# A change to a kernel

A Trainium2 kernel in raw Bass. Each change is traced through the code before it is run; then its result is given, and at the end why.

## The inputs

From the reference program:

~~~python
kernel_name = 'mk_xattn_ffn_d1_seqx_r4_ad5c67'
~~~

The reference program's inputs, by name, type and shape:

~~~text
x: float32 [16, 256, 256]
ctx_1024: float32 [16, 256, 256]
L0_xattn_Wq: float32 [256, 256]
L0_xattn_bq: float32 [256]
L0_xattn_Wk: float32 [256, 256]
L0_xattn_bk: float32 [256]
L0_xattn_Wv: float32 [256, 256]
L0_xattn_bv: float32 [256]
L0_xattn_Wo: float32 [256, 256]
L0_xattn_bo: float32 [256]
L0_ffn_clip_x: float32 [1]
L0_ffn_clip_down: float32 [1]
L0_ffn_w_gate: float32 [704, 256]
L0_ffn_w_up: float32 [704, 256]
L0_ffn_w_down: float32 [256, 704]
~~~

## The kernel

This version passes the check below. Parts that the changes do not touch are left out, as marked.

~~~python
from contextlib import ExitStack
import concourse.bass as bass
from concourse import mybir
FP32, BF16 = mybir.dt.float32, mybir.dt.bfloat16
ACT, ALU, AX = mybir.ActivationFunctionType, mybir.AluOpType, mybir.AxisListType
RMAX = bass.bass_isa.ReduceOp.max
P = 128
NB, N, C = 16, 256, 256
H, D = 16, 16
I = 704
IB = (I + P - 1) // P
IP = IB * P
I_LAST = I - (IB - 1) * P
KC = C // P
NT = N // P
W = NT * C
# ... lines 17 to 24 left out
QMAX = 127.0
MAGIC = 12582912.0
STEPS = NB + 4
LOOP_FROM, LOOP_TO = 4, NB - 2
class Batch:
    def __init__(self, i, off):
        self.i, self.off = i, off
        self.parity = off % 2
        self.active = i is not None or 0 <= off < NB
    def num(self, per, k=0):
        return per * self.off + k if self.i is None else self.i * (2 * per) + (per * self.off + k)
    def turn(self, per, k=0):
        return per * (self.off // 2) + k if self.i is None else self.i * per + (per * (self.off // 2) + k)
def wait(eng, sem, value):
    if isinstance(value, int) and value <= 0:
# ... lines 40 to 46 stand in the diff
        step(i, 1)
# ... lines 48 to 54 stand in the diff
        def sb(name, shape, dt):
            return es.enter_context(nc.sbuf_tensor(name, shape, dt))
        def sem(name):
            return es.enter_context(nc.semaphore(name))
# ... lines 59 to 74 left out
        v_sb = [carve(W) for _ in range(2)]
        x_sb = [tiles(carve(W)) for _ in range(2)]
        c_sb = [tiles(carve(W)) for _ in range(2)]
        xhat = tiles(carve(W))
        xT = tiles(carve(KC * N))
        cT = tiles(carve(KC * N))
        q_f, k_f = carve(KC * N), carve(KC * N)
        rest = carve(KC * N)
        q_p = carve(3 * KC * N // 2).bitcast(BF16).rearrange("p (r t) -> p r t", r=3)
        k_p = carve(3 * KC * N // 2).bitcast(BF16).rearrange("p (r t) -> p r t", r=3)
        oT = carve(4 * N).rearrange("p (g t) -> p g t", g=4)
        on = tiles(carve(W))
        attT = tiles(carve(KC * N))
        y_sb = tiles(carve(W))
        x2 = sb("x2", [P, NB * W], FP32)
# ... lines 90 to 92 left out
        def stage(words):
            a = yT[:, at[0]:at[0] + words]
            at[0] += words
            assert at[0] <= KC * TOK
            return a
# ... lines 98 to 108 stand in the diff
        diag = sb("diag", [P, KC, P], FP32)
        magic = sb("magic", [P, 1], FP32)
        minus_half = sb("minus_half", [P, NT], FP32)
        eps = sb("eps", [P, NT], FP32)
        zeros = sb("zeros", [P, NT, HALF], FP32)
        bq_c = sb("bq_c", [P, KC], FP32)
        bq4 = sb("bq4", [P, KC], FP32)
        bk_c = sb("bk_c", [P, KC], FP32)
        bv_r = sb("bv_r", [P, C], FP32)
        bo_r = sb("bo_r", [P, C], FP32)
        clips = sb("clips", [P, 2], FP32)
        clip_e = sb("clip_e", [P, 2], FP32)
        clip_s = sb("clip_s", [P, 2], FP32)
        w_max = sb("w_max", [P, 2 * IB + KC], FP32)
        w_scale = sb("w_scale", [P, 2 * IB + KC], FP32)
        w_inv = sb("w_inv", [P, 2 * IB + KC], FP32)
        d_row = sb("d_row", [P, C], FP32)
# ... lines 126 to 130 left out
        raw1 = sb("raw1", [P, NT, 6], FP32)
        mv1 = sb("mv1", [P, NT, 2], FP32)
        ve1 = sb("ve1", [P, NT], FP32)
        rstd1 = sb("rstd1", [P, NT], FP32)
        raw2 = sb("raw2", [P, NT, 6], FP32)
        mv2 = sb("mv2", [P, NT, 2], FP32)
        ve2 = sb("ve2", [P, NT], FP32)
        rstd2 = sb("rstd2", [P, NT], FP32)
        rec = sb("rec", [P, NT, H], FP32)
        y_max = sb("y_max", [P, NB], FP32)
# ... lines 141 to 155 left out
        bank = [es.enter_context(nc.psum_tensor(f"bank{n}", [P, 512], FP32)) for n in range(8)]
        S, ST, PV, M = bank[0:2], bank[2:4], bank[4:6], bank[6:8]
        q_dram = nc.dram_tensor("q_parts", [P, NB, 3, KC, N], BF16, kind="Internal").ap()
        k_dram = nc.dram_tensor("k_parts", [P, NB, 3, KC, N], BF16, kind="Internal").ap()
        x_v = x.rearrange("b (t p) c -> p b t c", p=P)
        c_v = ctxt.rearrange("b (t p) c -> p b t c", p=P)
        out_v = out.rearrange("b (t p) c -> p (b t) c", p=P)
# ... lines 163 to 171 stand in the diff
        xhat_done, xb_done = sem("xhat_done"), sem("xb_done")
        xT_done, xT_evac, cT_done, cT_evac = sem("xT_done"), sem("xT_evac"), sem("cT_done"), sem("cT_evac")
        q_done, q_evac, k_done, k_evac = sem("q_done"), sem("q_evac"), sem("k_done"), sem("k_evac")
        v_done, v_evac, vp_done = sem("v_done"), sem("v_evac"), sem("vp_done")
        q_part, q_split, k_part, k_split = sem("q_part"), sem("q_split"), sem("k_part"), sem("k_split")
        qk_written = sem("qk_written")
        stack_loaded = [[sem(f"stack_loaded{p}{n}") for n in range(2)] for p in range(2)]
        s_done, max_done = sem("s_done"), sem("max_done")
        m_hi, m_split, mT_done, m_evac = sem("m_hi"), sem("m_split"), sem("mT_done"), sem("m_evac")
        m_placed = [[sem(f"m_placed{p}{n}") for n in range(2)] for p in range(2)]
        st_done, exp_done, pv_done, oT_evac = sem("st_done"), sem("exp_done"), sem("pv_done"), sem("oT_evac")
        oTt_done, rec_done, on_done = sem("oTt_done"), sem("rec_done"), sem("on_done")
        att_done, att_evac, wo_done, x2_done = sem("att_done"), sem("att_evac"), sem("wo_done"), sem("x2_done")
        ln2_raw, ln2_mv, ln2_var, ln2_rstd = sem("ln2_raw"), sem("ln2_mv"), sem("ln2_var"), sem("ln2_rstd")
        y_done, y_maxed, yT_done, yT_evac = sem("y_done"), sem("y_maxed"), sem("yT_done"), sem("yT_evac")
# ... lines 187 to 191 left out
        out_written = [sem(f"out_written{n}") for n in range(2)]
# ... lines 193 to 195 left out
        def _(sp):
            for w, dst in zip(W_NAMES, nat):
                sp.dma_start(dst, w.rearrange("(m p) c -> p m c", p=P)).then_inc(attn_w_loaded, 16)
            def load_x(b):
                wait(sp, xhat_done, b.num(1, -1))
# ... lines 201 to 206 stand in the diff
            load_x(Batch(None, 0))
            sp.dma_start(bq_c[:, :], bq.rearrange("(m p) -> p m", p=P), allow_slow_non_contiguous=True).then_inc(consts_loaded, 16)
            sp.dma_start(bk_c[:, :], bk.rearrange("(m p) -> p m", p=P), allow_slow_non_contiguous=True).then_inc(consts_loaded, 16)
            sp.dma_start(bv_r[:, :], bv.partition_broadcast(P)).then_inc(consts_loaded, 16)
            sp.dma_start(bo_r[:, :], bo.partition_broadcast(P)).then_inc(consts_loaded, 16)
            sp.dma_start(clips[:, 0:1], clip_x.partition_broadcast(P)).then_inc(consts_loaded, 16)
            sp.dma_start(clips[:, 1:2], clip_down.partition_broadcast(P)).then_inc(consts_loaded, 16)
# ... lines 214 to 227 left out
            def parts_written(b):
                wait(sp, qk_written, b.num(32, 32))
            def place_max(b, half, loads_next=None):
                wait(sp, m_evac, b.num(2, half + 1))
                hs = slice(HALF * half, HALF * half + HALF)
                for part in range(2):
                    r = SPLIT_ROWS + part
                    if part and loads_next:
                        parts_written(loads_next)
                    sp.dma_start(QS[b.parity][r:r + 1, hs, :],
# ... lines 238 to 247 stand in the diff
                    parts_written(L)
                if L.active:
                    wait(sp, st_done, L.num(H, HALF - 2 * H))
                    load_stack(L, 0)
                if A.active:
                    wait(sp, q_split, A.num(1, 1))
                    sp.dma_start(q_dram[:, bass.ds(A.num(1), 1), :, :, :].rearrange("p o r m t -> p (o r) (m t)"), q_p)\
                        .then_inc(qk_written, 16)
# ... lines 256 to 276 left out
        def _(pool):
# ... lines 278 to 290 left out
            def split_max(b, half):
# ... lines 292 to 294 left out
                pool.tensor_tensor(m_hl[half][:, :, 0:HALF], m, zeros[:, :, :], ALU.add).then_inc(m_hi, 1)
# ... lines 296 to 298 left out
            def rstd(b, mv_done, mv, ve, var_done, out_, last_use, done):
                wait(pool, mv_done, b.num(1, 1))
                pool.tensor_tensor(ve[:, :], mv[:, :, 1], eps[:, :], ALU.add).then_inc(var_done, 1)
                pool.wait_ge(var_done, b.num(1, 1))
# ... lines 303 to 325 stand in the diff
                    for t in range(NT):
                        last = pool.tensor_tensor(VP[B.parity][:, t, :, 0:D],
                                                  v_sb[B.parity][:, t * C:t * C + C].rearrange("p (h d) -> p h d", h=H),
                                                  bv_r[:, :].rearrange("p (h d) -> p h d", h=H), ALU.add)
                    last.then_inc(vp_done, 1)
                if A.active:
# ... lines 332 to 337 stand in the diff
                    rstd(D_, ln2_mv, mv2, ve2, ln2_var, rstd2, y_done, ln2_rstd)
            run_steps(pool, step)
            for n in range(2):
# ... lines 341 to 351 left out
        def _(act):
            def evac_weights(w):
                act.wait_ge(wt_transposed, w + 1)
                nc.scalar.activation(WT[:, w, :, :].rearrange("p k c -> p (k c)"), bank[w][:, :], ACT.Copy)\
                    .then_inc(wt_copied, 1)
            for w in range(4):
                evac_weights(w)
            act.wait_ge(consts_loaded, 96)
# ... lines 360 to 412 stand in the diff
            def quant_y(c):
                wait(act, yu_ready, c.num(1))
                nc.scalar.activation(y_t[:, :].rearrange("p (k t) -> p k t", k=KC), yT_v[:, :, bass.ds(c.num(CH), CH)],
                                     ACT.Identity, scale=a_inv[0][:, :], bias=magic[:, :]).then_inc(yt_ready, 1)
            def gate_chunk(i, u, more):
# ... lines 418 to 420 left out
                for b in range(IB):
# ... lines 422 to 424 left out
                    nc.scalar.activation(silu[n % 2], bank[2 * (n % 4)][:, :], ACT.Silu,
                                         scale=gu_scale[:, b:b + 1]).then_inc(silu_done, 1)
# ... lines 427 to 448 left out
        def _(dve):
            own = [0]
            def own_step(ins):
# ... lines 452 to 506 stand in the diff
                last.then_inc(raw_done, 1)
            def aggregate(raw, mv, mv_done):
                for t in range(NT):
                    last = nc.vector.bn_aggr(mv[:, t, :], raw[:, t, :])
                last.then_inc(mv_done, 1)
            def normalise(dst, src, mv, rs):
                for t in range(NT):
                    last = nc.vector.tensor_scalar(dst[:, t, :], src[:, t, :], mv[:, t, 0:1], rs[:, t:t + 1],
# ... lines 515 to 532 stand in the diff
                            wait(dve, m_split, B.num(2, -2))
                        dve.wait_ge(s_done, B.num(H, h + 1))
# ... lines 535 to 584 stand in the diff
                dve.wait_ge(all_reduced, n + 1)
                own_step(nc.vector.tensor_scalar(a_scale[n][:, :], g_max[n][:, :], clip_s[:, n:n + 1], 1.0 / QMAX,
                                                 ALU.mult, ALU.mult))
            dve.wait_ge(y_maxed, NB)
            activation_scale(0, y_max[:, :])
            nc.vector.tensor_scalar(gu_scale[:, :], w_scale[:, 0:2 * IB], a_scale[0][:, :], None, ALU.mult)
            nc.vector.reciprocal(a_inv[0][:, :], a_scale[0][:, :]).then_inc(scale_ready, 1)
# ... lines 592 to 657 left out
        def _(pe):
            pe.wait_ge(idents_ready, 2)
            pe.wait_ge(attn_w_loaded, 64)
            for w in range(4):
                for m in range(KC):
                    for k in range(KC):
# ... lines 664 to 711 stand in the diff
                if g % 2 == 0:
                    wait(pe, oT_evac, b.num(2, half - 1))
                if g == 0:
                    pe.wait_ge(vp_done, b.num(1, 1))
                pe.wait_ge(exp_done, b.num(H, 4 * g + 4))
                for t in range(NT):
                    for j in range(4):
                        h = 4 * g + j
                        last = nc.tensor.matmul(PV[half][32 * j:32 * j + 32, (g % 2) * N:(g % 2) * N + N],
                                                VP[b.parity][:, t, h, :], PT[h % PT_RING][:, t * N:t * N + N],
                                                start=(t == 0), stop=(t == NT - 1), skip_group_check=True)
# ... lines 723 to 734 stand in the diff
                            pe.wait_ge(stack_loaded[B.parity][h // HALF], B.turn(192, 192))
                        wait(pe, max_done, B.num(H, h - 1))
                        q, k = QS[B.parity], KS[B.parity]
                        for t in range(NT):
# ... lines 739 to 741 left out
                    if C_.active:
                        if h % HALF == 0:
                            pe.wait_ge(m_placed[C_.parity][h // HALF], C_.turn(32, 32))
                        wait(pe, exp_done, C_.num(H, h - 1))
                        q, k = QS[C_.parity], KS[C_.parity]
                        for t in range(NT):
# ... lines 748 to 818 stand in the diff
                c = Batch(i, u)
                pe.wait_ge(yq_ready, c.num(1, 1))
                for b in range(IB):
# ... lines 822 to 868 left out
~~~

## The check

Each version is built for the chip and then run in the instruction-level simulator with its race detector on. The run must end, and the outputs must be finite and agree with the reference within bounds. A version can fail by a data race, a semaphore race, a deadlock, NaN or inf, wrong values, a read of memory that it has not written, or a refusal by the build. The simulator fills memory that was never written with NaN and refuses most reads of bytes that still belong to an earlier tile.

## Change 1, to the kernel above

~~~diff
--- before.py
+++ after.py
@@ -40,7 +40,7 @@
         return
     eng.wait_ge(sem, value)
 def run_steps(eng, step):
-    for s in range(LOOP_FROM):
+    for s in range(-1, LOOP_FROM):
         step(None, s)
     with eng.Fori(LOOP_FROM // 2, LOOP_TO // 2) as i:
         step(i, 0)
@@ -48,7 +48,7 @@
     for s in range(LOOP_TO, STEPS):
         step(None, s)
 def stages(i, s):
-    return [Batch(i, s - lag) for lag in range(5)]
+    return [Batch(i, s - lag) for lag in range(-1, 5)]
 def build(nc, x, ctxt, wq, bq, wk, bk, wv, bv, wo, bo, clip_x, clip_down, w_gate, w_up, w_down, out):
     es = ExitStack()
     with es:
@@ -98,11 +98,13 @@
         nat = [stage(KC * C).rearrange("p (m c) -> p m c", m=KC) for _ in range(4)]
         gu_nat = [stage(IB * C).rearrange("p (m c) -> p m c", m=IB) for _ in range(2)]
         d_nat = stage(KC * IP).rearrange("p (m c) -> p m c", m=KC)
-        quant = stage(IB * C)
+        spare = NB * W - 2 * IB * C - 3 * IB * C // 2
+        quant = [x2[:, spare + n * IB * C:spare + (n + 1) * IB * C] for n in range(2)] + [stage(IB * C)]
+        spare += 2 * IB * C
+        n_int = [x2[:, spare + n * IB * C // 2:spare + (n + 1) * IB * C // 2].bitcast(BF16) for n in range(3)]
         WT = sb("WT", [P, 4, KC, C], FP32)
         gu_int = [sb(f"gu_int{n}", [P, KC, IP], BF16) for n in range(2)]
         d_int = sb("d_int", [P, IB, C], BF16)
-        n_int = sb("n_int", [P, IB * C], BF16)
         ident = sb("ident", [P, P], FP32)
         ident16 = sb("ident16", [P, P], BF16)
         ones = sb("ones", [P, P], FP32)
@@ -163,9 +165,10 @@
         attn_w_loaded, ffn_w_loaded, consts_loaded = sem("attn_w_loaded"), sem("ffn_w_loaded"), sem("consts_loaded")
         zeroed, idents_ready, clip_exp = sem("zeroed"), sem("idents_ready"), sem("clip_exp")
         vec_step = sem("vec_step")
+        w_inv_ready, w_rounded = sem("w_inv_ready"), sem("w_rounded")
         int_ready, int_transposed, int_copied = sem("int_ready"), sem("int_transposed"), sem("int_copied")
         wt_transposed, wt_copied = sem("wt_transposed"), sem("wt_copied")
-        diag_ready, d_row_done, setup_done, bq_ready = sem("diag_ready"), sem("d_row_done"), sem("setup_done"), sem("bq_ready")
+        diag_ready, d_row_done, bq_ready = sem("diag_ready"), sem("d_row_done"), sem("bq_ready")
         x_loaded = [sem(f"x_loaded{n}") for n in range(2)]
         c_loaded = [sem(f"c_loaded{n}") for n in range(2)]
         ln1_raw, ln1_mv, ln1_var, ln1_rstd = sem("ln1_raw"), sem("ln1_mv"), sem("ln1_var"), sem("ln1_rstd")
@@ -201,6 +204,7 @@
                 wait(sp, xb_done, b.num(1, -1))
                 sp.dma_start(x_sb[b.parity], x_v[:, bass.ds(b.num(1), 1), :, :].rearrange("p o t c -> p (o t) c"))\
                     .then_inc(x_loaded[b.parity], 16)
+            def load_c(b):
                 wait(sp, cT_done, b.num(1, -1))
                 sp.dma_start(c_sb[b.parity], c_v[:, bass.ds(b.num(1), 1), :, :].rearrange("p o t c -> p (o t) c"))\
                     .then_inc(c_loaded[b.parity], 16)
@@ -238,10 +242,12 @@
                                  m_row[b.parity][half][HALF * part:HALF * part + HALF, :])\
                         .then_inc(m_placed[b.parity][half], 16)
             def step(i, s):
-                A, L, B, C_, _ = stages(i, s)
-                ahead = Batch(i, s + 1)
+                N_, A, L, B, C_, _ = stages(i, s)
+                ahead = Batch(i, s + 2)
                 if ahead.active:
                     load_x(ahead)
+                if N_.active:
+                    load_c(N_)
                 if C_.active:
                     place_max(C_, 1, L if L.active else None)
                 elif L.active:
@@ -303,23 +309,16 @@
                 wait(pool, last_use, b.num(1))
                 pool.tensor_tensor(out_[:, :], ve[:, :], minus_half[:, :], ALU.pow).then_inc(done, 1)
             def split3(b, evac, f, parts, part_done, split_done):
-                pool.wait_ge(evac, b.num(1, 1))
+                pool.wait_ge(evac, b.num(KC, KC))
                 pool.tensor_tensor(rest, f, parts[:, 0, :], ALU.subtract)
                 pool.tensor_tensor(parts[:, 1, :], f, parts[:, 0, :], ALU.subtract).then_inc(part_done, 1)
                 pool.wait_ge(part_done, b.num(1, 1))
                 pool.tensor_tensor(parts[:, 2, :], rest, parts[:, 1, :], ALU.subtract).then_inc(split_done, 1)
                 pool.wait_ge(split_done, b.num(1, 1))
             def step(i, s):
-                A, L, B, C_, D_ = stages(i, s)
+                N_, A, L, B, C_, D_ = stages(i, s)
                 if C_.active:
                     split_max(C_, 1)
-                if A.active:
-                    rstd(A, ln1_mv, mv1, ve1, ln1_var, rstd1, xhat_done, ln1_rstd)
-                    pool.wait_ge(x_loaded[A.parity], A.turn(16, 16))
-                    if i is None and s == 0:
-                        pool.wait_ge(consts_loaded, 96)
-                    pool.tensor_tensor(x2[:, bass.ds(A.num(W), W)].rearrange("p (t c) -> p t c", t=NT), x_sb[A.parity],
-                                       bo_r[:, :].unsqueeze(1).broadcast_to([P, NT, C]), ALU.add).then_inc(xb_done, 1)
                 if B.active:
                     pool.wait_ge(v_evac, B.num(1, 1))
                     wait(pool, pv_done, B.num(4, -4))
@@ -332,6 +331,13 @@
                     split3(A, q_evac, q_f, q_p, q_part, q_split)
                 if B.active:
                     split_max(B, 0)
+                if N_.active:
+                    if i is None and s == -1:
+                        pool.wait_ge(consts_loaded, 96)
+                    pool.wait_ge(x_loaded[N_.parity], N_.turn(16, 16))
+                    pool.tensor_tensor(x2[:, bass.ds(N_.num(W), W)].rearrange("p (t c) -> p t c", t=NT), x_sb[N_.parity],
+                                       bo_r[:, :].unsqueeze(1).broadcast_to([P, NT, C]), ALU.add).then_inc(xb_done, 1)
+                    rstd(N_, ln1_mv, mv1, ve1, ln1_var, rstd1, xhat_done, ln1_rstd)
                 if A.active:
                     split3(A, k_evac, k_f, k_p, k_part, k_split)
                 if D_.active:
@@ -360,53 +366,81 @@
             nc.scalar.activation(clip_e[:, :], clips[:, :], ACT.Exp, scale=-1.0).then_inc(clip_exp, 1)
             nc.scalar.activation(bq4[:, :], bq_c[:, :], ACT.Copy, scale=0.25).then_inc(bq_ready, 1)
             act.wait_ge(bq_ready, 1)
-            act.wait_ge(setup_done, 1)
+            def round_weights(n):
+                blocks = IB if n < 2 else KC
+                src = gu_nat[n] if n < 2 else d_nat
+                dst = quant[n].rearrange("p (m c) -> p m c", m=blocks)
+                act.wait_ge(w_inv_ready, n + 1)
+                for b in range(blocks):
+                    k = n * IB + b
+                    last = nc.scalar.activation(dst[:, b, :], src[:, b, :], ACT.Identity, scale=w_inv[:, k:k + 1],
+                                                bias=magic[:, :])
+                last.then_inc(w_rounded, 1)
+            def evac_ints():
+                act.wait_ge(int_transposed, 1)
+                for n in range(2):
+                    for k in range(KC):
+                        nc.scalar.activation(gu_int[n][:, k, :], bank[2 * n + k][:, :].bitcast(BF16)[:, 0:IP], ACT.Copy)
+                for k in range(2):
+                    nc.scalar.activation(d_int[:, 3 * k:3 * k + 3, :].rearrange("p b c -> p (b c)"),
+                                         bank[4 + k][:, :].bitcast(BF16)[:, 0:3 * C], ACT.Copy)
+                act.wait_ge(d_row_done, 1)
+                nc.scalar.activation(d_row[:, :], M[0][:, 0:C], ACT.Copy).then_inc(int_copied, 1)
             def evac_max(b, half):
                 act.wait_ge(mT_done, b.num(2, half + 1))
                 wait(act, m_placed[b.parity][half], b.turn(32))
-                src = M[0][:, :].bitcast(BF16)
+                src = M[1][:, :].bitcast(BF16)
                 nc.scalar.activation(m_row[b.parity][half][:, :], src[0:H, 0:N], ACT.Copy).then_inc(m_evac, 1)
             def evac_o(b, half):
                 act.wait_ge(pv_done, b.num(4, 2 * half + 2))
                 wait(act, oTt_done, b.num(2))
                 nc.scalar.activation(oT[:, 2 * half:2 * half + 2, :].rearrange("p g t -> p (g t)"), PV[half][:, :], ACT.Copy)\
                     .then_inc(oT_evac, 1)
-            def evac_qk(b, done, src, dst, parts, last_use, scale, bias, evac):
-                act.wait_ge(done, b.num(1, 1))
-                wait(act, last_use, b.num(1))
-                wait(act, qk_written, b.num(32))
+            def evac_qk(b, m, done, src, dst, parts, last_use, scale, bias, evac):
+                act.wait_ge(done, b.num(KC, m + 1))
+                if m == 0:
+                    wait(act, last_use, b.num(1))
+                    wait(act, qk_written, b.num(32))
                 for to in (dst, parts[:, 0, :]):
-                    for m in range(KC):
-                        last = nc.scalar.activation(to[:, m * N:m * N + N], src[:, m * N:m * N + N], ACT.Identity,
-                                                    scale=scale, bias=bias[:, m:m + 1])
+                    last = nc.scalar.activation(to[:, m * N:m * N + N], src[:, m * N:m * N + N], ACT.Identity,
+                                                scale=scale, bias=bias[:, m:m + 1])
                 last.then_inc(evac, 1)
             def step(i, s):
-                A, L, B, C_, D_ = stages(i, s)
+                N_, A, L, B, C_, D_ = stages(i, s)
                 for h in range(H):
                     if C_.active:
                         act.wait_ge(st_done, C_.num(H, h + 1))
                         wait(act, pv_done, C_.num(4, h // 4 - 1))
                         nc.scalar.activation(PT[h % PT_RING], ST[h % 2][:, :], ACT.Exp).then_inc(exp_done, 1)
-                    if h == 1 and C_.active:
-                        evac_max(C_, 1)
+                    if h == 0 and A.active:
+                        act.wait_ge(cT_done, A.num(1, 1))
+                        wait(act, v_done, A.num(1))
+                        nc.scalar.activation(cT.rearrange("p k t -> p (k t)"), M[1][:, :], ACT.Copy).then_inc(cT_evac, 1)
                     if h == 2 and D_.active:
                         evac_o(D_, 1)
-                    if h == 6 and A.active:
-                        evac_qk(A, q_done, M[1], q_f, q_p, q_split, 0.25, bq4, q_evac)
+                    if h == 3 and C_.active:
+                        evac_max(C_, 1)
+                    if h in (3, 5) and A.active:
+                        evac_qk(A, h // 5, q_done, M[0], q_f, q_p, q_split, 0.25, bq4, q_evac)
+                    if h in (7, 9) and A.active:
+                        evac_qk(A, h // 9, k_done, M[0], k_f, k_p, k_split, 1.0, bk_c, k_evac)
                     if h == 7 and D_.active:
                         act.wait_ge(att_done, D_.num(1, 1))
                         wait(act, wo_done, D_.num(1))
-                        nc.scalar.activation(attT.rearrange("p k t -> p (k t)"), M[0][:, :], ACT.Copy).then_inc(att_evac, 1)
-                    if h == 8 and A.active:
-                        evac_qk(A, k_done, M[1], k_f, k_p, k_split, 1.0, bk_c, k_evac)
+                        nc.scalar.activation(attT.rearrange("p k t -> p (k t)"), M[1][:, :], ACT.Copy).then_inc(att_evac, 1)
                     if h == 10 and C_.active:
                         evac_o(C_, 0)
-                    if h == 11 and B.active:
+                    if h == 14 and B.active:
                         evac_max(B, 0)
-                    if h == 14 and D_.active:
+                    if h == 15 and D_.active:
                         act.wait_ge(yT_done, D_.num(1, 1))
                         nc.scalar.activation(yT_v[:, :, bass.ds(D_.num(N), N)],
                                              M[1][:, :].rearrange("p (k t) -> p k t", k=KC), ACT.Copy).then_inc(yT_evac, 1)
+                if i is None and s == 0:
+                    for n in range(3):
+                        round_weights(n)
+                if i is None and s == 1:
+                    evac_ints()
             run_steps(act, step)
             act.wait_ge(scale_ready, 1)
             act.wait_ge(yT_evac, NB)
@@ -452,55 +486,35 @@
                 own[0] += 1
                 ins.then_inc(vec_step, 1)
                 dve.wait_ge(vec_step, own[0])
-            dve.wait_ge(ffn_w_loaded, 80)
-            dve.wait_ge(idents_ready, 2)
             nc.vector.memset(gu_nat[0][I_LAST:, IB - 1, :], 0.0)
             nc.vector.memset(gu_nat[1][I_LAST:, IB - 1, :], 0.0)
             nc.vector.memset(d_nat[:, :, I:IP], 0.0)
             for p in range(2):
                 nc.vector.memset(KS[p][SPLIT_ROWS:, :, :], 1.0)
-            nc.vector.memset(w_max[:, :], 1.0)
-            own_step(nc.vector.memset(n_int[:, :], 0.0))
-            rows = [(n, b, P if b < IB - 1 else I_LAST) for n in range(2) for b in range(IB)]
-            for n, b, r in rows:
-                nc.vector.tensor_reduce(w_max[0:r, n * IB + b:n * IB + b + 1], gu_nat[n][0:r, b, :], AX.X, ALU.max,
-                                        apply_absolute_value=True)
-            for m in range(KC):
-                last = nc.vector.tensor_reduce(w_max[:, 2 * IB + m:2 * IB + m + 1], d_nat[:, m, 0:I], AX.X, ALU.max,
-                                               apply_absolute_value=True)
-            own_step(last)
-            own_step(nc.vector.tensor_scalar(w_scale[:, :], w_max[:, :], 1.0 / QMAX, None, ALU.mult))
-            own_step(nc.vector.reciprocal(w_inv[:, :], w_scale[:, :]))
-            for n in range(3):
-                nat_n = gu_nat[n] if n < 2 else d_nat
-                blocks = IB if n < 2 else KC
-                width = C if n < 2 else IP
-                q3 = quant.rearrange("p (m c) -> p m c", m=blocks)
-                for b in range(blocks):
-                    k = n * IB + b
-                    last = nc.vector.tensor_scalar(q3[:, b, :], nat_n[:, b, :], w_inv[:, k:k + 1], QMAX, ALU.mult, ALU.min)
+            own_step(nc.vector.memset(y_max[:, :], 0.0))
+            def weight_scales():
+                dve.wait_ge(ffn_w_loaded, 80)
+                for n in range(2):
+                    nc.vector.tensor_reduce(w_max[:, n * IB:n * IB + IB], gu_nat[n], AX.X, ALU.max,
+                                            apply_absolute_value=True)
+                own_step(nc.vector.tensor_reduce(w_max[:, 2 * IB:2 * IB + KC], d_nat, AX.X, ALU.max,
+                                                 apply_absolute_value=True))
+                for n in range(2):
+                    last = nc.vector.memset(w_max[I_LAST:, n * IB + IB - 1:n * IB + IB], QMAX)
                 own_step(last)
-                own_step(nc.vector.tensor_scalar(quant, quant, -QMAX - 1.0, MAGIC, ALU.max, ALU.add))
-                wait(dve, int_transposed, n)
-                nc.vector.tensor_scalar(n_int[:, :], quant, MAGIC, None, ALU.subtract).then_inc(int_ready, 1)
-                dve.wait_ge(int_transposed, n + 1)
-                if n < 2:
-                    for k in range(KC):
-                        last = nc.vector.tensor_copy(gu_int[n][:, k, :], bank[4 + 2 * n + k][:, :].bitcast(BF16)[:, 0:IP])
-                else:
-                    for k in range(2):
-                        last = nc.vector.tensor_copy(d_int[:, 3 * k:3 * k + 3, :].rearrange("p b c -> p (b c)"),
-                                                     bank[4 + k][:, :].bitcast(BF16)[:, 0:3 * C])
-                last.then_inc(int_copied, 1)
-            for m in range(KC):
-                last = nc.vector.tensor_scalar(diag[:, m, :], ident[:, :], w_scale[:, 2 * IB + m:2 * IB + m + 1], None, ALU.mult)
-            last.then_inc(diag_ready, 1)
-            dve.wait_ge(d_row_done, 1)
-            nc.vector.tensor_copy(d_row[:, :], bank[6][:, 0:C])
-            dve.wait_ge(clip_exp, 1)
-            own_step(nc.vector.tensor_scalar(clip_e[:, :], clip_e[:, :], 1.0, None, ALU.add))
-            nc.vector.reciprocal(clip_s[:, :], clip_e[:, :]).then_inc(setup_done, 1)
-            own_step(nc.vector.memset(y_max[:, :], 0.0))
+                own_step(nc.vector.tensor_scalar(w_scale[:, :], w_max[:, :], 1.0 / QMAX, None, ALU.mult))
+                nc.vector.reciprocal(w_inv[:, :], w_scale[:, :]).then_inc(w_inv_ready, 3)
+                for m in range(KC):
+                    last = nc.vector.tensor_scalar(diag[:, m, :], ident[:, :], w_scale[:, 2 * IB + m:2 * IB + m + 1], None,
+                                                   ALU.mult)
+                last.then_inc(diag_ready, 1)
+                dve.wait_ge(clip_exp, 1)
+                own_step(nc.vector.tensor_scalar(clip_e[:, :], clip_e[:, :], 1.0, None, ALU.add))
+                own_step(nc.vector.reciprocal(clip_s[:, :], clip_e[:, :]))
+            def weight_ints():
+                for n in range(3):
+                    dve.wait_ge(w_rounded, n + 1)
+                    nc.vector.tensor_scalar(n_int[n], quant[n], MAGIC, QMAX, ALU.subtract, ALU.min).then_inc(int_ready, 1)
             def stats(src, raw, raw_done):
                 for t in range(NT):
                     last = nc.vector.bn_stats(raw[:, t, :], src[:, t, :])
@@ -515,18 +529,18 @@
                                                    ALU.subtract, ALU.mult)
                 return last
             def step(i, s):
-                A, L, B, C_, D_ = stages(i, s)
+                N_, A, L, B, C_, D_ = stages(i, s)
                 if D_.active:
                     x2_b = x2[:, bass.ds(D_.num(W), W)]
                     x2_t = x2_b.rearrange("p (t c) -> p t c", t=NT)
                 for h in range(H):
-                    if h == 0 and A.active:
-                        dve.wait_ge(x_loaded[A.parity], A.turn(16, 16))
-                    if h == 1 and A.active:
-                        dve.wait_ge(ln1_raw, A.num(1, 1))
-                    if h == 11 and D_.active:
+                    if h == 8 and N_.active:
+                        dve.wait_ge(x_loaded[N_.parity], N_.turn(16, 16))
+                    if h == 9 and N_.active:
+                        dve.wait_ge(ln1_raw, N_.num(1, 1))
+                    if h == 12 and D_.active:
                         dve.wait_ge(x2_done, D_.num(1, 1))
-                    if h == 12 and D_.active:
+                    if h == 13 and D_.active:
                         dve.wait_ge(ln2_raw, D_.num(1, 1))
                     if B.active:
                         if h == 0:
@@ -535,50 +549,52 @@
                         nc.vector.tensor_reduce(m_neg[B.parity][:, :, h], S[h % 2][:, :].rearrange("p (t k) -> p t k", t=NT),
                                                 AX.X, ALU.max, negate=True).then_inc(max_done, 1)
                     if h == 0 and A.active:
-                        stats(x_sb[A.parity], raw1, ln1_raw)
-                    if h == 1 and A.active:
-                        aggregate(raw1, mv1, ln1_mv)
-                    if h == 2 and A.active:
-                        dve.wait_ge(ln1_rstd, A.num(1, 1))
-                        wait(dve, xT_done, A.num(1))
-                        normalise(xhat, x_sb[A.parity], mv1, rstd1).then_inc(xhat_done, 1)
-                    if h == 2 and A.active:
                         dve.wait_ge(xT_done, A.num(1, 1))
-                        wait(dve, q_done, A.num(1))
-                        nc.vector.tensor_copy(xT.rearrange("p k t -> p (k t)"), M[1][:, :]).then_inc(xT_evac, 1)
-                    if h in (3, 4) and D_.active:
-                        t = h - 3
-                        ps = M[t % 2][:, :].rearrange("p (h e) -> p h e", h=H)
+                        wait(dve, q_done, A.num(KC))
+                        nc.vector.tensor_copy(xT.rearrange("p k t -> p (k t)"), M[0][:, :]).then_inc(xT_evac, 1)
+                    if h in (4, 6) and D_.active:
+                        t = h // 6
+                        ps = M[1][:, :].rearrange("p (h e) -> p h e", h=H)
                         dve.wait_ge(oTt_done, D_.num(2, t + 1))
                         nc.vector.reciprocal(rec[:, t, :], ps[:, :, D]).then_inc(rec_done, 1)
                         dve.wait_ge(rec_done, D_.num(2, t + 1))
                         wait(dve, att_done, D_.num(1))
                         nc.vector.tensor_tensor(on[:, t, :].rearrange("p (h d) -> p h d", h=H), ps[:, :, 0:D],
-                                                rec[:, t, :].unsqueeze(2).broadcast_to([P, H, D]), ALU.mult).then_inc(on_done, 1)
-                    if h == 5 and A.active:
-                        dve.wait_ge(cT_done, A.num(1, 1))
-                        wait(dve, v_done, A.num(1))
-                        nc.vector.tensor_copy(cT.rearrange("p k t -> p (k t)"), M[0][:, :]).then_inc(cT_evac, 1)
-                    if h == 9 and D_.active:
+                                                rec[:, t, :].unsqueeze(2).broadcast_to([P, H, D]), ALU.mult)\
+                            .then_inc(on_done, 1)
+                    if h == 8 and N_.active:
+                        stats(x_sb[N_.parity], raw1, ln1_raw)
+                    if h == 9 and N_.active:
+                        aggregate(raw1, mv1, ln1_mv)
+                    if h == 11 and D_.active:
                         dve.wait_ge(wo_done, D_.num(1, 1))
                         dve.wait_ge(xb_done, D_.num(1, 1))
-                        nc.vector.tensor_tensor(x2_b, M[0][:, :], x2_b, ALU.add).then_inc(x2_done, 1)
-                    if h == 10 and A.active:
+                        nc.vector.tensor_tensor(x2_b, M[1][:, :], x2_b, ALU.add).then_inc(x2_done, 1)
+                    if h == 12 and D_.active:
+                        stats(x2_t, raw2, ln2_raw)
+                    if h == 13 and D_.active:
+                        aggregate(raw2, mv2, ln2_mv)
+                    if h == 13 and N_.active:
+                        dve.wait_ge(ln1_rstd, N_.num(1, 1))
+                        wait(dve, xT_done, N_.num(1))
+                        normalise(xhat, x_sb[N_.parity], mv1, rstd1).then_inc(xhat_done, 1)
+                    if h == 14 and D_.active:
+                        dve.wait_ge(ln2_rstd, D_.num(1, 1))
+                        wait(dve, yT_done, D_.num(1))
+                        wait(dve, y_maxed, D_.num(1))
+                        normalise(y_sb, x2_t, mv2, rstd2).then_inc(y_done, 1)
+                    if h == 15 and A.active:
                         dve.wait_ge(v_done, A.num(1, 1))
                         wait(dve, vp_done, A.num(1, -1))
-                        nc.vector.tensor_copy(v_sb[A.parity], M[1][:, :]).then_inc(v_evac, 1)
-                    if h == 11 and D_.active:
-                        stats(x2_t, raw2, ln2_raw)
-                    if h == 12 and D_.active:
-                        aggregate(raw2, mv2, ln2_mv)
-                    if h == 13 and D_.active:
-                        dve.wait_ge(ln2_rstd, D_.num(1, 1))
-                        wait(dve, yT_done, D_.num(1))
-                        normalise(y_sb, x2_t, mv2, rstd2).then_inc(y_done, 1)
-                    if h == 14 and D_.active:
+                        nc.vector.tensor_copy(v_sb[A.parity], M[0][:, :]).then_inc(v_evac, 1)
+                    if h == 15 and D_.active:
                         dve.wait_ge(y_done, D_.num(1, 1))
                         nc.vector.tensor_reduce(y_max[:, bass.ds(D_.num(1), 1)], y_sb.rearrange("p t c -> p (t c)"), AX.X,
                                                 ALU.max, apply_absolute_value=True).then_inc(y_maxed, 1)
+                if i is None and s == -1:
+                    weight_scales()
+                if i is None and s == 0:
+                    weight_ints()
             run_steps(dve, step)
             def activation_scale(n, col_src):
                 nc.vector.tensor_reduce(g_col[n][:, :], col_src, AX.X, ALU.max).then_inc(col_ready, 1)
@@ -664,48 +680,43 @@
                         last = nc.tensor.transpose(bank[w][:, k * C + m * P:k * C + m * P + P], nat[w][:, m, k * P:k * P + P],
                                                    ident[:, :])
                 last.then_inc(wt_transposed, 1)
-            for n in range(3):
-                pe.wait_ge(int_ready, n + 1)
-                if n < 2:
-                    src = n_int[:, :].rearrange("p (m c) -> p m c", m=IB)
+            pe.wait_ge(wt_copied, 4)
+            pe.wait_ge(idents_ready, 4)
+            def transpose_ints():
+                pe.wait_ge(int_ready, 3)
+                for n in range(2):
+                    src = n_int[n].rearrange("p (m c) -> p m c", m=IB)
                     for k in range(KC):
-                        dst = bank[4 + 2 * n + k][:, :].bitcast(BF16)
+                        dst = bank[2 * n + k][:, :].bitcast(BF16)
                         for b in range(IB):
-                            last = nc.tensor.transpose(dst[:, b * P:b * P + P], src[:, b, k * P:k * P + P], ident16[:, :])
-                else:
-                    pe.wait_ge(int_copied, 2)
-                    src = n_int[:, :].rearrange("p (m c) -> p m c", m=KC)
-                    for b in range(IB):
-                        dst = bank[4 + b // 3][:, :].bitcast(BF16)
-                        for m in range(KC):
-                            o = (b % 3) * C + m * P
-                            last = nc.tensor.transpose(dst[:, o:o + P], src[:, m, b * P:b * P + P], ident16[:, :])
+                            nc.tensor.transpose(dst[:, b * P:b * P + P], src[:, b, k * P:k * P + P], ident16[:, :])
+                src = n_int[2].rearrange("p (m c) -> p m c", m=KC)
+                for b in range(IB):
+                    dst = bank[4 + b // 3][:, :].bitcast(BF16)
+                    for m in range(KC):
+                        o = (b % 3) * C + m * P
+                        last = nc.tensor.transpose(dst[:, o:o + P], src[:, m, b * P:b * P + P], ident16[:, :])
                 last.then_inc(int_transposed, 1)
-            pe.wait_ge(diag_ready, 1)
-            for m in range(KC):
-                last = nc.tensor.matmul(bank[6][:, m * P:m * P + P], ones[:, :], diag[:, m, :], start=True, stop=True)
-            last.then_inc(d_row_done, 1)
-            pe.wait_ge(wt_copied, 4)
-            pe.wait_ge(setup_done, 1)
-            pe.wait_ge(int_copied, 3)
-            pe.wait_ge(idents_ready, 4)
+                pe.wait_ge(diag_ready, 1)
+                pe.wait_ge(v_evac, 2)
+                for m in range(KC):
+                    last = nc.tensor.matmul(M[0][:, m * P:m * P + P], ones[:, :], diag[:, m, :], start=True, stop=True)
+                last.then_inc(d_row_done, 1)
             def transposes(dst, src):
                 for t in range(NT):
                     for k in range(KC):
                         last = nc.tensor.transpose(dst[:, k * N + t * P:k * N + t * P + P], src[:, t, k * P:k * P + P],
                                                    ident[:, :])
                 return last
-            def project(dst, w, src):
-                for m in range(KC):
-                    for k in range(KC):
-                        last = nc.tensor.matmul(dst[:, m * N:m * N + N], WT[:, w, k, m * P:m * P + P], src[:, k, :],
-                                                start=(k == 0), stop=(k == KC - 1))
+            def project(dst, w, src, m):
+                for k in range(KC):
+                    last = nc.tensor.matmul(dst[:, m * N:m * N + N], WT[:, w, k, m * P:m * P + P], src[:, k, :],
+                                            start=(k == 0), stop=(k == KC - 1))
                 return last
-            def project_tokens(dst, w, src):
-                for t in range(NT):
-                    for k in range(KC):
-                        last = nc.tensor.matmul(dst[:, t * C:t * C + C], src[:, k, t * P:t * P + P], WT[:, w, k, :],
-                                                start=(k == 0), stop=(k == KC - 1))
+            def project_tokens(dst, w, src, t):
+                for k in range(KC):
+                    last = nc.tensor.matmul(dst[:, t * C:t * C + C], src[:, k, t * P:t * P + P], WT[:, w, k, :],
+                                            start=(k == 0), stop=(k == KC - 1))
                 return last
             def pv_group(b, g):
                 half = g // 2
@@ -723,12 +734,12 @@
                 last.then_inc(pv_done, 1)
             def transpose_max(b, half):
                 pe.wait_ge(m_split, b.num(2, half + 1))
-                dst = M[0][:, :].bitcast(BF16)
+                dst = M[1][:, :].bitcast(BF16)
                 for t in range(NT):
                     last = nc.tensor.transpose(dst[0:H, t * P:t * P + P], m_hl[half][:, t, :], ident16[:, :])
                 last.then_inc(mT_done, 1)
             def step(i, s):
-                A, L, B, C_, D_ = stages(i, s)
+                N_, A, L, B, C_, D_ = stages(i, s)
                 for h in range(H):
                     if B.active:
                         if h % HALF == 0:
@@ -748,71 +759,75 @@
                             last = nc.tensor.matmul(ST[h % 2][:, t * N:t * N + N], k[0:SCORE_ROWS, h, t * P:t * P + P],
                                                     q[0:SCORE_ROWS, h, :], start=True, stop=True)
                         last.then_inc(st_done, 1)
-                    if h == 1 and C_.active:
-                        wait(pe, m_evac, C_.num(2, 1))
-                        transpose_max(C_, 1)
-                    if h == 2 and A.active:
+                    if h == 0 and A.active:
                         pe.wait_ge(xhat_done, A.num(1, 1))
                         wait(pe, v_evac, A.num(1))
+                        if i is None and s == 2:
+                            pe.wait_ge(int_copied, 1)
+                        transposes(M[0], xhat).then_inc(xT_done, 1)
+                        pe.wait_ge(c_loaded[A.parity], A.turn(16, 16))
+                        wait(pe, cT_evac, A.num(1))
                         wait(pe, yT_evac, A.num(1, -4))
-                        transposes(M[1], xhat).then_inc(xT_done, 1)
-                    if h in (3, 4) and D_.active:
-                        t = h - 3
+                        if C_.active:
+                            wait(pe, m_evac, C_.num(2, 1))
+                        transposes(M[1], c_sb[A.parity]).then_inc(cT_done, 1)
+                    if h == 1 and D_.active:
+                        pv_group(D_, 3)
+                    if h == 2 and C_.active:
+                        if A.active:
+                            pe.wait_ge(cT_evac, A.num(1, 1))
+                        wait(pe, m_evac, C_.num(2, 1))
+                        wait(pe, yT_evac, C_.num(1, -1))
+                        transpose_max(C_, 1)
+                    if h in (2, 4) and A.active:
+                        pe.wait_ge(xT_evac, A.num(1, 1))
+                        project(M[0], 0, xT, h // 4).then_inc(q_done, 1)
+                    if h in (3, 5) and D_.active:
+                        t = h // 5
                         if t == 0:
                             pe.wait_ge(oT_evac, D_.num(2, 2))
                             if C_.active:
                                 pe.wait_ge(m_evac, C_.num(2, 2))
-                            wait(pe, x2_done, D_.num(1))
+                            wait(pe, yT_evac, D_.num(1))
                         else:
-                            if A.active:
-                                pe.wait_ge(xT_evac, A.num(1, 1))
-                            wait(pe, yT_evac, D_.num(1))
+                            pe.wait_ge(on_done, D_.num(2, 1))
                         for g in range(4):
-                            last = nc.tensor.transpose(M[t % 2][:, g * P:g * P + P], oT[:, g, t * P:t * P + P], ident[:, :])
+                            last = nc.tensor.transpose(M[1][:, g * P:g * P + P], oT[:, g, t * P:t * P + P], ident[:, :])
                         last.then_inc(oTt_done, 1)
-                    if h == 5 and A.active:
-                        pe.wait_ge(c_loaded[A.parity], A.turn(16, 16))
-                        wait(pe, cT_evac, A.num(1))
-                        if C_.active:
-                            pe.wait_ge(m_evac, C_.num(2, 2))
-                        if D_.active:
-                            pe.wait_ge(on_done, D_.num(2, 1))
-                        transposes(M[0], c_sb[A.parity]).then_inc(cT_done, 1)
-                    if h == 6 and A.active:
-                        pe.wait_ge(xT_evac, A.num(1, 1))
-                        if D_.active:
-                            pe.wait_ge(on_done, D_.num(2, 2))
-                        project(M[1], 0, xT).then_inc(q_done, 1)
                     if h == 7 and D_.active:
                         pe.wait_ge(on_done, D_.num(2, 2))
+                        transposes(M[1], on).then_inc(att_done, 1)
+                    if h in (6, 7) and A.active:
+                        if h == 6:
+                            pe.wait_ge(q_evac, A.num(KC, KC))
+                            pe.wait_ge(cT_evac, A.num(1, 1))
+                        project(M[0], 1, cT, h - 6).then_inc(k_done, 1)
+                    if h in (8, 10) and D_.active:
+                        pe.wait_ge(att_evac, D_.num(1, 1))
+                        last = project_tokens(M[1], 3, attT, h // 10)
+                        if h == 10:
+                            last.then_inc(wo_done, 1)
+                    if h in (5, 9, 13) and C_.active:
+                        pv_group(C_, h // 4 - 1)
+                    if h in (12, 14) and A.active:
+                        pe.wait_ge(k_evac, A.num(KC, KC))
+                        last = project_tokens(M[0], 2, cT, h // 14)
+                        if h == 14:
+                            last.then_inc(v_done, 1)
+                    if h == 13 and B.active:
+                        if D_.active:
+                            pe.wait_ge(x2_done, D_.num(1, 1))
                         if A.active:
                             pe.wait_ge(cT_evac, A.num(1, 1))
-                        transposes(M[0], on).then_inc(att_done, 1)
-                    if h == 8 and A.active:
-                        pe.wait_ge(cT_evac, A.num(1, 1))
-                        pe.wait_ge(q_evac, A.num(1, 1))
-                        project(M[1], 1, cT).then_inc(k_done, 1)
-                    if h == 9 and D_.active:
-                        pe.wait_ge(att_evac, D_.num(1, 1))
-                        project_tokens(M[0], 3, attT).then_inc(wo_done, 1)
-                    if h == 10 and A.active:
-                        pe.wait_ge(k_evac, A.num(1, 1))
-                        project_tokens(M[1], 2, cT).then_inc(v_done, 1)
-                    if h == 11 and B.active:
-                        if D_.active:
-                            pe.wait_ge(x2_done, D_.num(1, 1))
-                        elif A.active:
-                            pe.wait_ge(cT_evac, A.num(1, 1))
+                        wait(pe, m_evac, B.num(2))
                         transpose_max(B, 0)
-                    if h == 14 and D_.active:
+                    if h == 15 and D_.active:
                         pe.wait_ge(y_done, D_.num(1, 1))
-                        if A.active:
-                            pe.wait_ge(v_evac, A.num(1, 1))
+                        if B.active:
+                            pe.wait_ge(m_evac, B.num(2, 1))
                         transposes(M[1], y_sb).then_inc(yT_done, 1)
-                    if h == 1 and D_.active:
-                        pv_group(D_, 3)
-                    if h in (5, 9, 13) and C_.active:
-                        pv_group(C_, h // 4 - 1)
+                if i is None and s == 1:
+                    transpose_ints()
             run_steps(pe, step)
             pe.wait_ge(yT_evac, NB)
             def gate_chunk(i, u):
~~~

### Trace

1. The hunks in order.
- `run_steps` starts at s=-1, and `stages` gains `N_` (lag -1).
- `quant` and `n_int` move mostly into `x2`; only `quant[2]` stays staged.
- Semaphores: `w_inv_ready` and `w_rounded` added, `setup_done` dropped.
- SP: `load_c` split from `load_x`; x loaded two ahead, ctxt one ahead.
- Pool: `split3` waits for KC evacuations; the x2 seed and `rstd` move to `N_`.
- ACT: `round_weights` after s=0, `evac_ints` after s=1, per-half `evac_qk`, and M[0]/M[1] reassigned.
- DVE: setup becomes `weight_scales` (s=-1) and `weight_ints` (s=0); LN1 moves to `N_`.
- PE: `transpose_ints` after s=1, split projections, new waits on M.

2. Step numbering. With s=-1, N_=0 and A=-1 is inactive. At s=2, N_=3, A=2, L=1, B=0. The loop has i=2..6, thus s=4..13, with ahead at most 15. The tail is s=14..19: N_=15 at s=14, and ahead=16 is inactive. Every batch is loaded once.

3. Loads. `load_x` of batch b waits for `xhat_done` and `xb_done` >= b-1, so both readers of batch b-2 are done. At s=4, b=6 needs 5, which batch 4's normalise gave in DVE step 3. `load_c` of b=5 needs `cT_done` >= 4, given by PE in step 3. Neither reuse nor a cycle is a problem here.

4. Space. `IB*C` = 1536 and `NB*W` = 8192. Spare = 8192-3072-2304 = 2816. quant[0] holds words 2816..4351, quant[1] 4352..5887, and the three n_int take 768 words each, ending at 8192. Staging: 4*512 + 2*1536 + 1536 + 1536 = 8192 words, which meets `KC*TOK` exactly if TOK is NB*N.

5. Does an x2 seed overwrite quant[0]? Batch 5 covers 2560..3071, which overlaps, and the pool seeds it at s=4. Before that the pool waits for `q_evac` of A=4, which follows PE step 4, which follows the s=2 wait on `int_copied`, itself after `int_ready` 3. The overlap is ordered. n_int starts in batch 11, later still.

6. Scales. I_LAST is 64. Full reductions write all w_max columns; rows 64.. of the last blocks reduce zeros to 0, and `own_step` precedes the memset to QMAX, giving scale 1, not 0. Missing `QMAX` clamps before rounding are replaced by `min` after subtracting MAGIC; values are at most about 127 in size, so the lower clamp is idle. The early memsets need the load DMAs to avoid padding; their lines are left out, and the count 80 fits five disjoint loads.

7. Removed DVE waits on `idents_ready`. At s=-1, h=13, DVE waits for `ln1_rstd`, incremented by the pool after its setup, before `weight_scales` reads ident. ACT reads magic after `w_inv_ready`, downstream of the same pool work. `w_inv_ready` rises by 3 in one completion, so thresholds 1, 2 and 3 are all met by one producer. The Trainium skill gives compute semaphores as incrementing by 1, but the printed code shows no refusal of 3.

8. Progress at startup. ACT ends s=0 waiting for w_inv, given by DVE at s=-1. DVE ends s=0 waiting for `w_rounded`. PE ends s=1 waiting for `int_ready` 3 and `v_evac` 2, given by DVE through s=1. ACT ends s=1 waiting for `int_transposed` and `d_row_done`. These waits form no cycle.

9. M[1] chain in a full step: cT at h0, max half 1 at h2, oT transposes at h3 and h5, att at h7, wo at h8/h10, max half 0 at h13, yT at h15. The respective waits are on the previous yT_evac and m_evac, cT_evac, m_evac 2, on_done 1, on_done 2, att_evac, x2_done, and m_evac B.num(2,1). Each protects the preceding read. M[0]: xT waits v_evac, q waits xT_evac, k waits q_evac KC, v waits k_evac KC. The q halves share a bank: PE may write q half 1 at h=4 while ACT still reads half 0 from h=3, since PE waits only for `xT_evac`. PE issues `project(M[0],0,xT,1)` with no wait for q_evac A.num(KC,1). Does something else order it? Between them PE passes h=3, whose waits (`max_done`, `exp_done`, `oT_evac`, `m_evac`, `yT_evac`) need B, C_ or D_. At s=0 none of these is active, so q half 1 follows q half 0 at once.

10. Consequence of that. `q_done` 1 lets ACT read columns 0..255 of M[0] twice, while PE writes columns 256..511 of the same bank. The bytes are disjoint, but the Trainium skill's PSUM page says a PE write with an ACT read in one bank and quadrant collides even at disjoint columns. Whether the check's detector works per byte or per bank is not shown, but the task's class of data races includes bank conflicts. The k halves at h=6 and h=7 have the same form.

11. Setup banks. `transpose_ints` writes gate blocks to bank[0], bank[1], up to bank[2], bank[3], down to bank[4], bank[5]. `S = bank[0:2]`, so S[0] is bank[0]. ACT's `evac_ints` waits for `int_transposed` 1 and first copies bank[0][:, 0:IP] as BF16, that is fp32 columns 0..383. What holds back the next PE write to S[0]?

12. PE at s=2, h=0 runs the `if B.active` block first. With B=0 it waits for `stack_loaded[0][0]` >= 192; `max_done` value is -1 and is skipped. Then come the score matmuls of head 0. Their lines 739 to 741 are left out, but DVE reads `S[h % 2]` after `s_done` h+1, so they fill S[0]. Only afterwards, in `if h == 0 and A.active`, stands `pe.wait_ge(int_copied, 1)`. That wait comes too late for bank[0].

13. Could `stack_loaded` imply the evacuation? SP loads batch 0's stack at s=1 from q/k parts whose splits follow ACT's step 0 evacuations. ACT's `evac_ints` stands after step 1. `v_evac` 2 comes from DVE and `diag_ready` from DVE; neither follows `int_transposed`. So ACT's read of bank[0] and PE's write of the same bytes in S[0] have no order. The stack DMAs can finish well before, and the write can also destroy gate weights before the copy.

14. Weighing. Deadlock, space and uninitialised reads find no support. The full overlap on bank[0] in steps 12 and 13 is unordered on the same bytes; the half-bank overlaps of steps 9 and 10 depend on bank granularity. Wrong values would be a consequence of the race. The forecast is a data race in PSUM, at bank[0] when PE enters s=2, unless the bank-level conflict at s=0 is reported earlier.

Verdict before the run: it fails with a data race (chance of passing: 10 in 100).

### Result

The version failed with a data race.

~~~text
PsumBankConflict: PSUM bank conflict (core 0): Activation READ(bank6) and the earlier PE WRITE(bank6) both use PSUM bank 6, partitions 0-31, and nothing orders them: the earlier instruction is PE instruction #28 and engine Activation is only synchronized with PE instructions through #26.
Prior Instruction I-3248 :  PE Matmult out=[dt.float32@bank6_set+256:[[512, 128], [1, 256]]] in=[dt.float32@arena_set+18176:[[24576, 128], [1, 256]], dt.float32@WT_set+384:[[2048, 128], [1, 128]]] start_tensor_calc=False stop_tensor_calc=True tile_size=(128, 128) tile_position=(0, 0)  update:S[q_done]++1
Current Instruction I-974 : ACT Activation wait:S[q_done]>=1 out=[dt.float32@arena_set+18944:[[24576, 128], [1, 256]]] in=[dt.float32@bank6_set:[[512, 128], [1, 256]], dt.float32@bq4_set:[[2, 128], [1, 1]], 0.25, 0] func=ActivationFunctionType.Identity 
~~~

## Trying a fix

Steps 9 and 10 found it: I-3248 writes `bank6_set+256`, q half 1, while I-974, released by `q_done` 1, reads half 0. Each second half of q and k needs the first's evacuation. Steps 12 and 13 name the late `int_copied` wait, mended too.

~~~diff
--- before.py
+++ after.py
@@ -763,6 +763,4 @@
                         pe.wait_ge(xhat_done, A.num(1, 1))
                         wait(pe, v_evac, A.num(1))
-                        if i is None and s == 2:
-                            pe.wait_ge(int_copied, 1)
                         transposes(M[0], xhat).then_inc(xT_done, 1)
                         pe.wait_ge(c_loaded[A.parity], A.turn(16, 16))
@@ -782,4 +780,5 @@
                     if h in (2, 4) and A.active:
                         pe.wait_ge(xT_evac, A.num(1, 1))
+                        wait(pe, q_evac, A.num(KC, h // 4))
                         project(M[0], 0, xT, h // 4).then_inc(q_done, 1)
                     if h in (3, 5) and D_.active:
@@ -802,4 +801,5 @@
                             pe.wait_ge(q_evac, A.num(KC, KC))
                             pe.wait_ge(cT_evac, A.num(1, 1))
+                        wait(pe, k_evac, A.num(KC, h - 6))
                         project(M[0], 1, cT, h - 6).then_inc(k_done, 1)
                     if h in (8, 10) and D_.active:
@@ -829,4 +829,5 @@
                 if i is None and s == 1:
                     transpose_ints()
+                    pe.wait_ge(int_copied, 1)
             run_steps(pe, step)
             pe.wait_ge(yT_evac, NB)
~~~

PE now starts each second half only after ACT has finished the first. ACT reaches those evacuations at h=3 and h=7, needing no later PE work, so no cycle appears. The moved `int_copied` wait precedes every score write at s=2, and `evac_ints` needs only signals PE has already given. Remaining risk lies in left-out lines and in races that the early stop hid. Chance of passing: 80 in 100.

The patched version passed the check.

The run passed with both changes in one try, so it confirms that order suffices under this check but does not test the `int_copied` move alone; the patched version was not run on a chip. It cures the reported conflict and keeps the per-half signals. It gives up the overlap of PE's second half with ACT's reading of the first. The waits for the first halves add nothing: PE already waited at h=6 and h=12 of the previous batch.

## Why change 1 failed

Disjoint columns do not separate two engines in PSUM: the Trainium skill's PSUM page judges by bank and quadrant, and the message does the same. Before the change, one increment followed both halves, and PE waited for `q_evac` or `k_evac` before refilling the bank. A chip run could be harmed: that page reports `PSUM_COLLISION` and wrong reads for overlapping TensorE-write and ScalarE-read streams, disjoint columns included. Chip timing here was not run.

The trace in hindsight. Steps 9 and 10 decided it, naming the reported pair. Step 14 rightly forecast a PSUM race but put "at bank[0] when PE enters s=2" first and kept the conflict at s=0 as the exception; the exception is what was reported. Its "depend on bank granularity" is true, but the PSUM page already settles that granularity for the chip, and the message settles step 10's doubt about the detector.

The second fault, steps 11 to 13, was never reported, since the run stopped earlier. It rests partly on left-out score and stack-load lines. The patched version lacks it, because `pe.wait_ge(int_copied, 1)` now follows `transpose_ints()`, before any step-2 score matmul. Steps 4, 6 and 7 also leaned on left-out TOK, load and Pool setup lines.

To carry over. When a change signals each half of a PSUM bank separately and the other engine reads the first half on its own signal, check that the producer's next write to that bank and quadrant waits for that read; disjoint columns do not separate them.
